# A change to a kernel

A Trainium2 kernel in raw Bass. Each change is traced through the code before it is run; then its result is given, and at the end why.

## The inputs

From the reference program:

~~~python
kernel_name = 'mk_early_fusion_d2_tok_img1024_r4_2afa81'
~~~

The reference program's inputs, by name, type and shape:

~~~text
x: float32 [8, 256, 256, 1]
txt: float32 [8, 32, 256]
L0_tok_Wa: float32 [1024, 1]
L0_tok_ba: float32 [1]
L0_tok_Wd1: float32 [3072, 3]
L0_tok_bd1: float32 [3]
L0_tok_Wd2: float32 [12288, 3]
L0_tok_bd2: float32 [3]
L0_tok_Wd3: float32 [49152, 3]
L0_tok_bd3: float32 [3]
L0_attn_Wq: float32 [256, 256]
L0_attn_bq: float32 [256]
L0_attn_Wk: float32 [256, 256]
L0_attn_bk: float32 [256]
L0_attn_Wv: float32 [256, 256]
L0_attn_bv: float32 [256]
L0_ffn_router_weight: float32 [8, 256]
L0_ffn_correction_bias: float32 [8]
L0_ffn_w_gate: float32 [8, 256, 128]
L0_ffn_w_up: float32 [8, 256, 128]
L0_ffn_w_down: float32 [8, 128, 256]
L0_ffn_sw_gate: float32 [256, 128]
L0_ffn_sw_up: float32 [256, 128]
L0_ffn_sw_down: float32 [128, 256]
L1_attn_Wq: float32 [256, 256]
L1_attn_bq: float32 [256]
L1_attn_Wk: float32 [64, 256]
L1_attn_bk: float32 [64]
L1_attn_Wv: float32 [64, 256]
L1_attn_bv: float32 [64]
L1_attn_Wo: float32 [256, 256]
L1_attn_bo: float32 [256]
L1_ffn_gate_w: float32 [8, 256]
L1_ffn_lb_bias: float32 [8]
L1_ffn_expert_gate_w: float32 [8, 128, 256]
L1_ffn_expert_up_w: float32 [8, 128, 256]
L1_ffn_expert_down_w: float32 [8, 256, 128]
L1_ffn_shared_gate_w: float32 [256, 256]
L1_ffn_shared_up_w: float32 [256, 256]
L1_ffn_shared_down_w: float32 [256, 256]
~~~

## The kernel

This version passes the check below. Parts that the changes do not touch are left out, as marked.

~~~python
from contextlib import ExitStack
import concourse.bass as bass
from concourse import mybir
ALU = mybir.AluOpType
ACT = mybir.ActivationFunctionType
# ... lines 6 to 11 stand in the diff
RG = P // IMGS
SIDE = 256
D = 256
KC = D // P
ROWS = SIDE // RG
TXT_T = 2
NT = ROWS + TXT_T
TOK = NT * P
POS = TOK // IMGS
GT = 3
NG = NT // GT
GW = GT * P
REST = NT - GT
NPW = 6
NE = 8
LN_EPS = 1e-5
# ... lines 28 to 44 left out
WCOLS = {0: (9 * KC * P, 9 * KC * P, 9 * D), 1: (10 * KC * P, 10 * KC * P, 10 * D)}
def wait(eng, sem, value):
    if isinstance(value, int) and value <= 0:
        return
    eng.wait_ge(sem, value)
class Own:
# ... lines 51 to 55 left out
    def settle(self):
        self.eng.wait_ge(self.sem, self.base + self.n)
    def loop(self, lo, hi, per, body):
        start = self.base + self.n
        with self.eng.Fori(lo, hi) as i:
            self.base, self.n = start + (i - lo) * per, 0
            body(i)
            assert self.n == per, (self.n, per)
        self.base, self.n = start + (hi - lo) * per, 0
def build(nc, A, out):
# ... lines 66 to 75 left out
    def keep(name, shape, dt=F32):
        size = 4
        for n in shape[1:]:
            size *= n
        t = at(name, shape, dt, top[0])
        top[0] += (size + 31) // 32 * 32
        return t
    h = keep("h", [P, NT, D])
    xTh = keep("xTh", [P, KC, TOK], F32R)
    xTl = keep("xTl", [P, KC, TOK], F32R)
    ident = keep("ident", [P, P])
    same_img = keep("same_img", [P, P])
    far_mask = keep("far_mask", [P, P])
    spread = keep("spread", [P, 2, P])
    halves = keep("halves", [P, 2])
    ones = keep("ones", [P, P])
    stats = keep("stats", [P, NT, 6])
# ... lines 93 to 98 stand in the diff
    bq1 = keep("bq1", [P, 3])
    bo1 = keep("bo1", [P, D])
    cb0 = keep("cb0", [P, NE])
    lb1 = keep("lb1", [P, NE])
    rw = [keep(f"rw{x}", [P, KC, NE]) for x in range(2)]
    rwh = [keep(f"rwh{x}", [P, KC, NE], F32R) for x in range(2)]
    rwl = [keep(f"rwl{x}", [P, KC, NE], F32R) for x in range(2)]
    cmb = keep("cmb", [P, NT, 10])
    R1 = top[0]
    o = [R1]
    def seq(name, shape, dt=F32, cur=o):
        size = 4
        for n in shape[1:]:
            size *= n
        t = at(name, shape, dt, cur[0])
        cur[0] += (size + 31) // 32 * 32
        return t
# ... lines 116 to 127 left out
    o[0] = max(o[0], R1 + 2 * 3 * 10 * D * 4 + 4 * sum(WCOLS[0]))
# ... lines 129 to 131 left out
    lg = seq("lg", [P, 10])
# ... lines 133 to 139 left out
    wb = [base0 + NT * D * 4]
    qkv_raw = seq("qkv_raw", [P, 3, KC, D], cur=wb)
    qkv_h = seq("qkv_h", [P, 3, KC, D], F32R, cur=wb)
    qkv_l = seq("qkv_l", [P, 3, KC, D], F32R, cur=wb)
    assert wb[0] <= base0 + NT * D * 4 + 2 * KC * TOK * 4
    FW = 3 * 10 * D * 4
    wk = [R1 + 3 * FW]
    xwh = seq("xwh", [P, KC, GW], F32R, cur=wk)
    xwl = seq("xwl", [P, KC, GW], F32R, cur=wk)
    xn = seq("xn", [P, GT, D], cur=wk)
    qT = seq("qT", [P, KC, GW], cur=wk)
    km2 = seq("km2", [P, KC, GW], cur=wk)
    qsq = seq("qsq", [P, KC, GW], cur=wk)
    ksq = seq("ksq", [P, KC, GW], cur=wk)
    qs = seq("qs", [P, GW], cur=wk)
    ks = seq("ks", [P, GW], cur=wk)
    v_sb = seq("v_sb", [P, GT, D], cur=wk)
# ... lines 157 to 164 left out
    assert wd0_at <= R1 + 2 * FW and R1 + 2 * FW + 4 * sum(WCOLS[0]) <= wd0_end
    for L in range(2):
        n = sum(WCOLS[L])
# ... lines 168 to 171 left out
    def w_part(t, L, part):
        ne = 9 + L
        a = sum(WCOLS[L][:part])
        v = t[:, a:a + WCOLS[L][part]]
        return v.rearrange("p (e k i) -> p e k i", e=ne, k=KC) if part < 2 else v.rearrange("p (e d) -> p e d", e=ne)
    fk = [R1 + 3 * FW]
    xnc = seq("xnc", [P, 2, GT, D], cur=fk)
# ... lines 179 to 182 left out
    t2 = seq("t2", [P, NT, NE], cur=fk)
    t3 = seq("t3", [P, NT, NE], cur=fk)
    tot = seq("tot", [P, 2 * NE], cur=fk)
    hk = [fk[0]]
    sg = seq("sg", [P, 2, GW], cur=hk)
# ... lines 188 to 193 stand in the diff
    PR = seq("PR", [P, (NRA + NRB) * 3, CW], cur=k1)
    VA = [seq(f"VA{p}", [P, NKT, NGQ, 32], cur=k1) for p in range(2)]
    qf = [seq(f"qf{p}", [P, 3, POS], cur=k1) for p in range(2)]
    qh = seq("qh", [P, 3, POS], F32R, cur=k1)
    ql = seq("ql", [P, 3, POS], F32R, cur=k1)
# ... lines 199 to 201 left out
    xn1 = at("xn1", [P, 2, GT, D], F32, k1[0])
# ... lines 203 to 209 left out
    ak = [max(k1[0], o[0], wk[0], hk[0])]
    recb = at("recb", [P, NGQ, POS], F32, ak[0])
    a1raw = seq("a1raw", [P, KC, 3 * P], cur=ak)
    lgT = seq("lgT", [NE, 2, GW], cur=ak)
    assert ak[0] - 4 * NGQ * POS >= max(k1[0], o[0], wk[0], hk[0])
    xnp = at("xnp", [P, 2, GT, D], F32, ak[0])
    a1h = seq("a1h", [P, KC, 3 * P], F32R, cur=ak)
    a1l = seq("a1l", [P, KC, 3 * P], F32R, cur=ak)
    wo = seq("wo", [P, NGQ // 2, D], cur=ak)
    assert 6 * D * 4 <= 2 * KC * 3 * P * 4
    PS = ctx.enter_context(nc.psum_tensor("PS", [P, 8, 512], F32))
# ... lines 221 to 225 left out
    S = {}
    def sem(name):
        if name not in S:
            S[name] = ctx.enter_context(nc.semaphore(name))
        return S[name]
    names = """d_x0 d_x1 t_det t_T t_ev t_acc d_txt d_const d_masks d_wd d_wD d_bias d_qkv d_small d_w0 d_w10 d_w11 d_a1 d_wo d_out
        dve_own act_own pool_own var_ready std_ready
        dots_ready dots_sum wex_in wex_ready wts_ready dsc_ready img_done
# ... lines 234 to 240 stand in the diff
    for n in names:
        sem(n)
    for c in "cep":
# ... lines 244 to 250 stand in the diff
    block = ctx.enter_context(nc.Block())
    def group_ps(bank):
        return PS[:, bank:bank + 2, :].rearrange("p b (t c) -> p (b t) c", t=2)[:, 0:GT, :]
    def img(t, i):
        return t.rearrange("p (j c) -> p j c", j=NT)[:, :, ds(i * RG, RG)]
# ... lines 256 to 278 left out
    def _(sp):
        for n in range(2):
            sp.dma_start(x_in[:, n * 8:n * 8 + 8, :], A["x"][:, n * 8:n * 8 + 8, :]).then_inc(s[f"d_x{n}"], 16)
        for n, t in enumerate((ident, same_img, far_mask)):
# ... lines 283 to 291 left out
        sp.dma_start(bv0[:, :], A["bv0"].broadcast_to([P, D])).then_inc(s["d_small"], 16)
        sp.dma_start(bq1[:, :], A["bq1"]).then_inc(s["d_small"], 16)
        sp.dma_start(bo1[:, :], A["bo1"].broadcast_to([P, D])).then_inc(s["d_small"], 16)
        sp.dma_start(cb0[:, :], A["cb0"].broadcast_to([P, NE])).then_inc(s["d_small"], 16)
        sp.dma_start(lb1[:, :], A["lb1"].broadcast_to([P, NE])).then_inc(s["d_small"], 16)
        for L in range(2):
# ... lines 298 to 321 left out
        sp.wait_ge(s["e_const"], 2)
# ... lines 323 to 344 left out
        half = sum(WCOLS[1]) // 2
        for n in range(2):
            sp.dma_start(W_raw[1][:, n * half:(n + 1) * half], A["w1"][:, n * half:(n + 1) * half]).then_inc(s[f"d_w1{n}"], 16)
        with sp.Fori(0, NG) as g:
            sp.wait_ge(s["f1_acc"], 10 * (g + 1))
            sp.dma_start(out[:, ds(g * GT, GT), :], h[:, ds(g * GT, GT), :]).then_inc(s["d_out"], 16)
        sp.wait_ge(s["d_out"], 16 * NG)
    @block.gpsimd
    def _(pool):
        own = Own(pool, s["pool_own"])
        nc.gpsimd.memset(ones[:, :], 1.0).then_inc(s["const_pool"], 1)
        nc.gpsimd.memset(unit[:, :], 1.0).then_inc(s["const_pool"], 1)
        nc.gpsimd.memset(cmb[:, :, :], 1.0).then_inc(s["const_pool"], 1)
        pool.wait_ge(s["const_pool"], 3)
        pool.wait_ge(s["qkv_hi"], 1)
        nc.gpsimd.tensor_tensor(qkv_l[:, :, :, :], qkv_raw[:, :, :, :], qkv_h[:, :, :, :].bitcast(F32), ALU.subtract).then_inc(s["qkv_split"], 1)
        pool.wait_ge(s["d_small"], 16 * 8)
        pool.wait_ge(s["qkv_hi"], 2)
        for L in range(2):
            nc.gpsimd.tensor_tensor(rwl[L][:, :, :], rw[L][:, :, :], rwh[L][:, :, :].bitcast(F32), ALU.subtract).then_inc(s["rw_split0"], 1)
        n0 = sum(WCOLS[0]) // NG
        def l0(i):
            pool.wait_ge(s["b_aqk"], 2 * i + 1)
            wait(pool, s["b_d2"], i)
            nc.gpsimd.tensor_tensor(qs[:, :], qsq[:, 0], qsq[:, 1], ALU.add)
            pool.wait_ge(s["b_aqk"], 2 * i + 2)
            nc.gpsimd.tensor_tensor(ks[:, :], ksq[:, 0], ksq[:, 1], ALU.add).then_inc(s["b_qs"], 1)
            pool.wait_ge(s["b_xn"], i + 1)
            for t in range(GT):
                nc.gpsimd.tensor_tensor(h[:, ds(i * GT + t, 1), :].squeeze(1), h[:, ds(i * GT + t, 1), :].squeeze(1), bv0[:, :], ALU.add).then_inc(s["b_hb"], 1)
            pool.wait_ge(s["w_hi0"], i + 1)
            nc.gpsimd.tensor_tensor(W_l[0][:, ds(i * n0, n0)], W_raw[0][:, ds(i * n0, n0)], W_h[0][:, ds(i * n0, n0)].bitcast(F32), ALU.subtract).then_inc(s["w_split0"], 1)
        l0(0)
        with pool.Fori(1, NG) as i:
            l0(i)
        pool.wait_ge(s["e_a1h"], 1)
        nc.gpsimd.tensor_tensor(a1l[:, :, :], a1raw[:, :, :], a1h[:, :, :].bitcast(F32), ALU.subtract).then_inc(s["e_a1"], 1)
        pool.wait_ge(s["f0_acc"], NG * 9)
        nc.gpsimd.memset(neg1[:, :], -1.0).then_inc(s["e_const"], 1)
        nc.gpsimd.memset(MX[:, :, :], 0.0).then_inc(s["e_const"], 1)
        def low_halves(i):
            for m in range(3):
# ... lines 387 to 389 left out
                nc.gpsimd.tensor_tensor(ql[:, m], qf[i % 2][:, m], qh[:, m].bitcast(F32), ALU.subtract).then_inc(s["e_split"], 1)
# ... lines 391 to 396 left out
            own(nc.gpsimd.memset(VA[p][0:KT, :, 1::2, 0:1], 1.0))
        own(nc.gpsimd.memset(recb[:, :, :], 0.0))
        own.settle()
        pool.sem_inc(s["e_const"], 1)
        low_halves(1)
# ... lines 402 to 408 stand in the diff
            pool.wait_ge(s["e_y"], i + 1)
            for q in range(NGQ // 2):
                nc.gpsimd.tensor_tensor(img(yT[:, q, :], i), recb[:, 2 * q, :].rearrange("p (j c) -> p j c", j=NT),
                                        recb[:, 2 * q + 1, :].rearrange("p (j c) -> p j c", j=NT), ALU.add).then_inc(s["e_yt"], 1)
        for it in range(1, IMGS + 3):
# ... lines 414 to 417 left out
            if 3 <= it < 6:
                for j in range((it - 3) * NG, (it - 2) * NG):
                    nc.gpsimd.tensor_tensor(h[:, j, :], h[:, j, :], bo1[:, :], ALU.add).then_inc(s["e_bo"], 1)
        pool.wait_ge(s["e_yl"], (NGQ + 2) * NLATE)
        n1 = sum(WCOLS[1]) // NG
        for g in range(NPW):
            z = slice(g * n1, g * n1 + n1)
            pool.wait_ge(s["w_hi1"], g + 1)
            nc.gpsimd.tensor_tensor(W_l[1][:, z], W_raw[1][:, z], W_h[1][:, z].bitcast(F32), ALU.subtract).then_inc(s["w_split1"], 1)
    @block.scalar
    def _(act):
        A_ = nc.scalar.activation
        for j in range(NCK // 4):
            act.wait_ge(s["t_T"], j + 1)
            A_(detT[:, j * 4 * P:(j + 1) * 4 * P], PS[:, j, :], ACT.Copy).then_inc(s["t_ev"], 1)
        act.wait_ge(s["d_qkv"], 16)
        A_(qkv_h[:, :, :, :], qkv_raw[:, :, :, :], ACT.Copy).then_inc(s["qkv_hi"], 1)
        act.wait_ge(s["d_small"], 16 * 8)
        A_(rwh[0][:, :, :], rw[0][:, :, :], ACT.Copy)
        A_(rwh[1][:, :, :], rw[1][:, :, :], ACT.Copy).then_inc(s["qkv_hi"], 1)
        act.wait_ge(s["wex_in"], 1)
        A_(wex[:, 0:9], wex[:, 0:9], ACT.Exp)
        A_(wex[:, 9:10], lg[:, 9:10], ACT.Exp, scale=-1.0).then_inc(s["wex_ready"], 1)
        act.wait_ge(s["wts_ready"], 1)
        for n in (2, 1, 0):
            c = 3 * (2 - n) + 2
            A_(dsc[n][:, :, :], det[n][:, 2], ACT.Copy, scale=wts[:, c:c + 1]).then_inc(s["dsc_ready"], 1)
        roots = [0]
        def std(a, n):
            roots[0] += 1
            act.wait_ge(s["var_ready"], roots[0])
            A_(rstd[:, a:a + n], mt[:, 0, a:a + n], ACT.Sqrt).then_inc(s["std_ready"], 1)
        std(0, GT)
        n0 = sum(WCOLS[0]) // NG
        def ln_hi(i):
            act.wait_ge(s["b_T"], i + 1)
            wait(act, s["b_v"], i)
            A_(xwh[:, :, :].rearrange("p k (t c) -> p t k c", t=GT), group_ps(2).rearrange("p t (k c) -> p t k c", k=KC), ACT.Copy).then_inc(s["b_hi"], 1)
        def l0(i, prev, cur, nxt):
            if cur:
                wait(act, s["b_qs"], i)
                act.wait_ge(s["b_dqk"], 2 * i + 1)
                A_(qsq[:, :, :], qT[:, :, :], ACT.Square).then_inc(s["b_aqk"], 1)
            if prev:
                act.wait_ge(s["b_pt"], i)
                wait(act, s["b_av"], i - 1)
                A_(PT[:, :, :], PS[:, 7, 0:GW].rearrange("p (t c) -> p t c", t=GT), ACT.Copy).then_inc(s["b_ptev"], 1)
            if cur:
                act.wait_ge(s["b_dqk"], 2 * i + 2)
                A_(ksq[:, :, :], km2[:, :, :], ACT.Square, scale=0.5).then_inc(s["b_aqk"], 1)
                act.wait_ge(s["b_v"], i + 1)
                wait(act, s["b_av"], i)
                A_(v_sb[:, :, :], group_ps(4), ACT.Copy).then_inc(s["b_vev"], 1)
            if nxt:
                ln_hi(i + 1)
            if cur:
                if isinstance(i, int) and i == 0:
                    act.wait_ge(s["d_w0"], 16)
                A_(W_h[0][:, ds(i * n0, n0)], W_raw[0][:, ds(i * n0, n0)], ACT.Copy).then_inc(s["w_hi0"], 1)
# ... lines 477 to 479 left out
                for t in range(GT):
                    ins = A_(Pm[:, t], dm[:, t], ACT.Exp, bias=hb[:, t:t + 1], scale=-0.5, accum_out=rs[:, t:t + 1])
                ins.then_inc(s["b_exp"], 1)
        ln_hi(0)
        std(GT, REST)
        l0(0, False, True, True)
        with act.Fori(1, NG - 1) as i:
# ... lines 487 to 489 left out
        std(0, REST)
        def high(c, g, bank):
            act.wait_ge(s[f"{c}_T"], g + 1)
            A_(xTh[:, :, ds(g * GW, GW)].rearrange("p k (t c) -> p t k c", t=GT), group_ps(bank).rearrange("p t (k c) -> p t k c", k=KC), ACT.Copy).then_inc(s[f"{c}_hi"], 1)
        def logits(L, g, b, bank):
            act.wait_ge(s[f"f{L}_lg"], g + 1)
            A_(lgT[:, b], PS[0:NE, bank, 0:GW], ACT.Copy).then_inc(s[f"f{L}_lgT"], 1)
        def prep(c, off, L=None):
            for g in range(NG):
                high(c, g, g % 2 * 2 + off)
                if g == 1:
                    std(REST, GT)
                if L is not None and g:
                    logits(L, g - 1, (g - 1) % 2, 6)
            if L is not None:
                logits(L, NG - 1, 1, 6)
        def sigmoid(L, bank):
            if L == 0:
                act.wait_ge(s["f0_lgt"], NG)
                A_(sc[:, :, :], PS[:, bank, 0:NT * NE].rearrange("p (j e) -> p j e", e=NE), ACT.Sigmoid).then_inc(s["f0_sig"], 1)
# ... lines 510 to 518 stand in the diff
                    act.wait_ge(s[f"f{L}_gu"], n + 1)
                    A_(sg[:, b], PS[:, b, 0:GW], ACT.Silu).then_inc(s[f"f{L}_silu"], 1)
# ... lines 521 to 528 stand in the diff
        A_(a1h[:, :, :], a1raw[:, :, :], ACT.Copy).then_inc(s["e_a1h"], 1)
# ... lines 530 to 537 stand in the diff
        def high_part(i, m):
            act.wait_ge(s["e_prev"], 3 * i + m + 1)
            if m == 0:
                wait(act, s["e_oh"], 16 * i)
                wait(act, s["e_split"], 3 * i)
            A_(qh[:, m], qf[i % 2][:, m], ACT.Copy).then_inc(s["e_hi3"], 1)
        def turn(it):
            for U in range(NU):
# ... lines 546 to 548 left out
                if U - 1 == VT_U and live(it, 1):
                    i = it - 1
                    if i == 0:
                        act.wait_ge(s["e_const"], 3)
                    act.wait_ge(s["e_vt"], i + 1)
                    wait(act, s["e_avt"], (i - 1) * NAV)
                    for kt in range(NKT):
                        ins = A_(VA[i % 2][0:KT, kt, :, :].rearrange("p (a x) (b d) -> p a (x b) d", x=2, b=2)[:, :, 0:4:3, :],
                                 PS[0:KT, 7, kt * P + 64:kt * P + P].rearrange("p (a b d) -> p a b d", a=2, b=2), ACT.Copy)
                    ins.then_inc(s["e_va"], 1)
                if live(it, 2):
# ... lines 560 to 567 left out
                    A_(PR[0:KT, ca:cb + 1:cb - ca, :], PS[0:KT, b:b + 2, 0:CW], ACT.Exp).then_inc(s["e_exp"], 1)
# ... lines 569 to 593 left out
        def y_raw(i, n):
            act.wait_ge(s["e_avt"], NAV * i + NKT * (n + 1))
            wait(act, s["e_y"], i - 2)
            A_(yr[i % 3][:, Y_G[n]], PS[:, 6, 0:POS], ACT.Copy).then_inc(s["e_yr"], 1)
# ... lines 598 to 605 left out
        n1 = sum(WCOLS[1]) // NG
        A_(unit[:, :], unit[:, :], ACT.Sqrt)
        for c in range(NG):
# ... lines 609 to 611 left out
            A_(W_h[1][:, z], W_raw[1][:, z], ACT.Copy).then_inc(s["w_hi1"], 1)
        std(0, NT)
# ... lines 614 to 619 left out
        experts(1, 3)
    @block.vector
    def _(dve):
        V = nc.vector
        own = Own(dve, s["dve_own"])
        roots = [0]
        def moments(a, n):
            z = slice(a, a + n)
            me, mo = stats[:, z, 1], stats[:, z, 4]
            own(V.tensor_tensor(mt[:, 0, z], me, mo, ALU.add))
            own(V.tensor_tensor(mt[:, 1, z], me, mo, ALU.subtract))
            own(V.tensor_tensor(mt[:, 2, z], stats[:, z, 2], stats[:, z, 5], ALU.add))
            own.settle()
            own(V.tensor_scalar(mv[:, z, 0], mt[:, 0, z], 0.5, None, ALU.mult))
            own(V.scalar_tensor_tensor(out=mt[:, 3, z], in0=mt[:, 1, z], scalar=0.25, in1=mt[:, 1, z], op0=ALU.mult, op1=ALU.mult))
            own.settle()
            own(V.scalar_tensor_tensor(out=mv[:, z, 1], in0=mt[:, 2, z], scalar=1.0 / D, in1=mt[:, 3, z], op0=ALU.mult, op1=ALU.add))
            own.settle()
            V.tensor_scalar(mt[:, 0, z], mv[:, z, 1], LN_EPS, None, ALU.add).then_inc(s["var_ready"], 1)
# ... lines 639 to 644 left out
        for n in range(NLV):
# ... lines 646 to 655 left out
            V.tensor_tensor(det[n][:, 0], lv[:, :, 0, :], lv[:, :, 1, :], ALU.subtract).then_inc(s["t_det"], 1)
            V.tensor_tensor(det[n][:, 1], hv[:, :, 0, :], hv[:, :, 1, :], ALU.add).then_inc(s["t_det"], 1)
            V.tensor_tensor(det[n][:, 2], hv[:, :, 0, :], hv[:, :, 1, :], ALU.subtract).then_inc(s["t_det"], 1)
            if n == NLV - 1:
                V.tensor_tensor(app[n], lv[:, :, 0, :], lv[:, :, 1, :], ALU.add).then_inc(s["t_det"], 1)
# ... lines 661 to 677 left out
        V.tensor_reduce(lg[:, :], dmul[:, :, :], AX_X, ALU.add).then_inc(s["dots_ready"], 1)
# ... lines 679 to 687 left out
        V.tensor_tensor(e3, l3, wmx[:, :].unsqueeze(2).broadcast_to([P, 3, 3]), ALU.subtract).then_inc(s["wex_in"], 1)
# ... lines 689 to 699 left out
        V.tensor_scalar(app[2], app[2], wts[:, 9:10], None, ALU.mult).then_inc(s["wts_ready"], 1)
        dve.wait_ge(s["wts_ready"], 1)
        for n in (2, 1, 0):
# ... lines 703 to 712 left out
            dst = app[n - 1][:, :, :] if n else h[:, 0:ROWS, :]
# ... lines 714 to 719 left out
        def bn(j, tile):
            return V.bn_stats(stats[:, ds(j, 1), :].squeeze(1), tile)
# ... lines 722 to 733 left out
        def ln_lo(i):
            dve.wait_ge(s["b_hi"], i + 1)
            V.tensor_tensor(xwl[:, :, :].rearrange("p k (t c) -> p t k c", t=GT), group_ps(2).rearrange("p t (k c) -> p t k c", k=KC),
                            xwh[:, :, :].rearrange("p k (t c) -> p t k c", t=GT).bitcast(F32), ALU.subtract).then_inc(s["b_x"], 1)
        def l0(i, prev, cur, nxt):
# ... lines 739 to 770 left out
            if cur:
# ... lines 772 to 778 left out
                V.tensor_scalar(hb[:, :], mn[:, :], 0.5, None, ALU.mult).then_inc(s["b_dm"], 1)
# ... lines 780 to 795 left out
        moments(0, REST)
# ... lines 797 to 800 left out
        def low(c, g, bank):
            dve.wait_ge(s[f"{c}_hi"], g + 1)
            V.tensor_tensor(xTl[:, :, ds(g * GW, GW)].rearrange("p k (t c) -> p t k c", t=GT), group_ps(bank).rearrange("p t (k c) -> p t k c", k=KC),
                            xTh[:, :, ds(g * GW, GW)].rearrange("p k (t c) -> p t k c", t=GT).bitcast(F32), ALU.subtract).then_inc(s[f"{c}_lo"], 1)
        def prep(c, buf, off):
            for g in range(NG):
                low(c, g, g % 2 * 2 + off)
                if g + 2 == NG - 1:
                    invert(REST, GT)
                if g + 2 < NG:
                    xn_(c, g + 2, buf[:, g % 2])
        def bias_logits():
            dve.wait_ge(s["f1_lgt"], NG)
            V.tensor_tensor(sc[:, :, :], PS[:, 7, 0:NT * NE].rearrange("p (j e) -> p j e", e=NE),
                            lb1[:, :].unsqueeze(1).broadcast_to([P, NT, NE]), ALU.add).then_inc(s["f1_lraw"], 1)
        def compare(L):
            if L == 0:
                dve.wait_ge(s["f0_sig"], 1)
                own(V.tensor_tensor(sv[:, :, :], sc[:, :, :], cb0[:, :].unsqueeze(1).broadcast_to([P, NT, NE]), ALU.add))
# ... lines 820 to 833 left out
                own(V.tensor_tensor(t1[:, :, 4:6], t3[:, :, 0:2], t3[:, :, 6:8], ALU.add))
# ... lines 835 to 838 left out
                own(V.tensor_tensor(sv[:, :, :].rearrange("p j (g q) -> p j g q", g=2), sv[:, :, :].rearrange("p j (g q) -> p j g q", g=2),
                                    t2[:, :, 4:6].unsqueeze(3).broadcast_to([P, NT, 2, 4]), ALU.mult))
# ... lines 841 to 850 left out
        def weigh(L):
            own(V.tensor_reduce(t1[:, :, :], ra[:, :, :, :], AX_X, ALU.add))
# ... lines 853 to 855 left out
            own(V.tensor_tensor(t3[:, :, :], t2[:, :, :], sc[:, :, :], ALU.mult))
            own.settle()
            own(V.tensor_reduce(t1[:, :, 0:1].squeeze(2), t3[:, :, :], AX_X, ALU.add))
            own.settle()
            own(V.tensor_scalar(t1[:, :, 1:2].squeeze(2), t1[:, :, 0:1].squeeze(2), (1e-20, 1e-8)[L], None, ALU.add))
            own.settle()
            own(V.reciprocal(t1[:, :, 2:3].squeeze(2), t1[:, :, 1:2].squeeze(2)))
            own.settle()
            rcp = t1[:, :, 2:3].broadcast_to([P, NT, NE])
            if L == 0:
                own(V.tensor_tensor(cmb[:, :, 0:NE], t3[:, :, :], rcp, ALU.mult))
                own.settle()
                return
            own(V.tensor_tensor(sv[:, :, :], t3[:, :, :], rcp, ALU.mult))
            own.settle()
            own(V.tensor_reduce(tot[:, 0:NE], t2[:, :, :].rearrange("p j e -> p e j"), AX_X, ALU.add))
            own(V.tensor_reduce(tot[:, NE:2 * NE], sv[:, :, :].rearrange("p j e -> p e j"), AX_X, ALU.add))
            own.settle()
            dve.sem_inc(s["f1_tot"], 1)
        def average():
# ... lines 876 to 880 left out
            own(V.tensor_tensor(t1[:, 2, :], PS[:, 7, NE:2 * NE], t1[:, 1, :], ALU.mult))
            own.settle()
            own(V.tensor_tensor(cmb[:, :, 0:NE], t2[:, :, :], t1[:, 2:3, :].broadcast_to([P, NT, NE]), ALU.mult))
            own.settle()
        def experts(L, gu, before_last=None):
            ne = 9 + L
            per = gu * ne
            def gated(n, k):
                b = k % 2
                dve.wait_ge(s[f"f{L}_silu"], n + 1)
                wait(dve, s[f"f{L}_ah"], n - 1)
                V.tensor_tensor(aa[:, b], sg[:, b], PS[:, 2 + b, 0:GW], ALU.mult).then_inc(s[f"f{L}_mul"], 1)
            def low(n, k):
                b = k % 2
# ... lines 895 to 903 stand in the diff
                wait(dve, s[f"f{L}_acc"], n)
                for t in range(GT):
                    hj = h[:, ds(g * GT + t, 1), :].squeeze(1)
                    ins = V.scalar_tensor_tensor(out=hj, in0=PS[:, b + t // 2, (t % 2) * D:(t % 2) * D + D],
                                                 scalar=cmb[:, ds(g * GT + t, 1), e:e + 1].squeeze(1), in1=hj, op0=ALU.mult, op1=ALU.add)
                ins.then_inc(s[f"f{L}_acc"], 1)
            def body(r, first=False):
                for k in range(per):
                    n = r * per + k
                    if first and k == 0:
                        compare(L)
                    gated(n, k)
                    if first and k == 1 and L == 1:
                        average()
                    low(n, k)
# ... lines 919 to 932 stand in the diff
            dve.wait_ge(s[f"f{L}_acc"], NG * ne)
        def ahead(c, buf):
            invert(0, REST)
            xn_(c, 0, buf[:, 0])
            xn_(c, 1, buf[:, 1])
        ahead("c", xnc)
        l0(NG, True, False, False)
# ... lines 940 to 955 stand in the diff
            if m == 2:
                wait(dve, s["e_vt"], i - 1)
            V.tensor_scalar(qf[i % 2][:, m], PS[:, project_bank(i, m), 0:POS], bq1[:, m:m + 1], (0.25, 0.25, 1.0)[m], ALU.add, ALU.mult).then_inc(s["e_prev"], 1)
        def turn(it):
            for U in range(NU):
                k, c = s_at(U)
                if live(it, k):
                    i, hf = it - k, c // (NSH // 2)
                    dve.wait_ge(s["e_s"], NSH * i + c + 1)
                    if i == 0 and c == 0:
                        dve.wait_ge(s["e_const"], 2)
# ... lines 967 to 972 left out
                for i, b in maxima_at(it, U):
# ... lines 974 to 977 left out
                    V.tensor_tensor(Ml[:, b], PS[0:NSH, 7, 0:P], Mh[:, b].bitcast(F32), ALU.subtract).then_inc(s["e_msplit"], 1)
# ... lines 979 to 983 left out
                for c in late_at(it, U):
# ... lines 985 to 993 left out
                    V.scalar_tensor_tensor(out=b, in0=yr[i % 3][:, g], scalar=halves[:, g % 2:g % 2 + 1], in1=b, op0=ALU.mult, op1=ALU.mult)\
                        .then_inc(s["e_yl"], 1)
                    if g % 2:
                        a = (qf[0][:, 0], qf[0][:, 2])[g // 2]
                        dve.wait_ge(s["e_yl"], late_done(c) - 1)
                        V.tensor_tensor(img(yT[:, g // 2, :], i), a.rearrange("p (j c) -> p j c", j=NT), b.rearrange("p (j c) -> p j c", j=NT), ALU.add)\
# ... lines 1000 to 1004 left out
        dve.wait_ge(s["e_bo"], NT)
        dve.wait_ge(s["e_pr"], 3 * IMGS)
        def residual(g):
            z = slice(g * GT, g * GT + GT)
            dve.wait_ge(s["g_wo"], g + 1)
            V.tensor_tensor(h[:, z, :], group_ps(2 * (g % 3)), h[:, z, :], ALU.add).then_inc(s["g_res"], 1)
            dve.wait_ge(s["g_res"], g + 1)
            for t in range(GT):
                own(bn(g * GT + t, h[:, g * GT + t, :]))
        def low_weights(c):
            z = slice(c * n1, c * n1 + n1)
            dve.wait_ge(s["w_hi1"], c + 1)
            V.tensor_tensor(W_l[1][:, z], W_raw[1][:, z], W_h[1][:, z].bitcast(F32), ALU.subtract).then_inc(s["w_split1"], 1)
# ... lines 1018 to 1023 left out
        moments(0, NT)
        n1 = sum(WCOLS[1]) // NG
# ... lines 1026 to 1035 left out
        experts(1, 3)
    @block.tensor
    def _(pe):
# ... lines 1039 to 1046 left out
        def warm_up(n):
            for _ in range(n):
                M(PS[:, 6, 0:GW].rearrange("p (t c) -> p t c", t=GT), ones[:, :], same_img[:, :].unsqueeze(1).broadcast_to([P, GT, P]), start=True, stop=True)
        def det_transposes(j):
# ... lines 1051 to 1053 left out
            for c in range(4 * j, 4 * j + 4):
                at_ = flat[0][:, c * P:c * P + P] if c < n0 else flat[1][:, (c - n0) * P:(c - n0) * P + P] if c < n0 + n1 \
# ... lines 1056 to 1058 left out
        def det_dots(j):
            pe.wait_ge(s["t_ev"], j + 1)
            n0, n1 = (sizes[0] - ND) // P, sizes[1] // P
            for c in range(4 * j, 4 * j + 4):
                a, first, last = (96, 0, n0 - 1) if c < n0 else (48, n0, n0 + n1 - 1) if c < n0 + n1 else (0, n0 + n1, n0 + n1 + 1)
# ... lines 1064 to 1075 left out
        M(PS[:, 7, 0:10], same_img[:, :], lg[:, :], start=True, stop=True).then_inc(s["dots_sum"], 1)
        def transposes(i):
            pe.wait_ge(s["b_xn"], i + 1)
            wait(pe, s["b_dqk"], 2 * i)
            for t in range(GT):
                for k in range(KC):
                    c = (t % 2) * D + k * P
                    ins = nc.tensor.transpose(PS[:, 2 + t // 2, c:c + P], xn[:, t, k * P:k * P + P], ident[:, :])
            ins.then_inc(s["b_T"], 1)
        def l0(i, prev, cur, nxt):
            if cur:
                pe.wait_ge(s["b_x"], i + 1)
                wait(pe, s["b_res"], i - 1)
                for m in range(4):
                    c = (m % 2) * P
                    ins = split3(PS[:, m, 0:GW], [(qkv_h[:, m // 2, k, c:c + P], qkv_l[:, m // 2, k, c:c + P], xwh[:, k], xwl[:, k]) for k in range(KC)])
                ins.then_inc(s["b_qk"], 1)
            if prev:
                pe.wait_ge(s["b_exp"], i)
                for t in range(GT):
                    ins = nc.tensor.transpose(PS[:, 7, t * P:t * P + P], Pm[:, t], ident[:, :])
                ins.then_inc(s["b_pt"], 1)
            if cur:
                wait(pe, s["b_vev"], i)
                for t in range(GT):
                    ins = split3(PS[:, 4 + t // 2, (t % 2) * D:(t % 2) * D + D],
                                 [(xwh[:, k, t * P:t * P + P], xwl[:, k, t * P:t * P + P], qkv_h[:, 2, k], qkv_l[:, 2, k]) for k in range(KC)])
                ins.then_inc(s["b_v"], 1)
            if prev:
# ... lines 1105 to 1108 left out
                for t in range(GT):
                    ins = M(PS[:, t // 2, (t % 2) * D:(t % 2) * D + D], PT[:, t], v_sb[:, t], start=True, stop=True)
# ... lines 1111 to 1131 left out
        with pe.Fori(2, NG - 1) as i:
# ... lines 1133 to 1135 left out
        def transpose_group(c, g, buf, bank):
            pe.wait_ge(s[f"{c}_xn"], g + 1)
            for t in range(GT):
                for k in range(KC):
                    at_ = (t % 2) * D + k * P
                    ins = nc.tensor.transpose(PS[:, bank + t // 2, at_:at_ + P], buf[:, t, k * P:k * P + P], ident[:, :])
            ins.then_inc(s[f"{c}_T"], 1)
        def router(L, c, g, bank):
# ... lines 1144 to 1146 left out
            split3(PS[0:NE, bank, 0:GW], [(rwh[L][:, k], rwl[L][:, k], xTh[:, k, ds(g * GW, GW)], xTl[:, k, ds(g * GW, GW)]) for k in range(KC)])\
                .then_inc(s[f"f{L}_lg"], 1)
        def router_back(L, g, b, bank):
            pe.wait_ge(s[f"f{L}_lgT"], g + 1)
            for t in range(GT):
                c = (g * GT + t) * NE
                ins = nc.tensor.transpose(PS[:, bank, c:c + NE], lgT[:, b, t * P:t * P + P], ident[0:NE, 0:NE])
            ins.then_inc(s[f"f{L}_lgt"], 1)
        def prep(c, buf, off, L):
            for g in range(NG):
                if g > 1:
                    pe.wait_ge(s[f"{c}_lo"], g - 1)
                transpose_group(c, g, buf[:, g % 2], g % 2 * 2 + off)
                if g:
                    router(L, c, g - 1, 6)
                if g > 1:
                    router_back(L, g - 2, g % 2, 7)
            router(L, c, NG - 1, 6)
            router_back(L, NG - 2, 0, 7)
            router_back(L, NG - 1, 1, 7)
# ... lines 1167 to 1182 stand in the diff
            Gh, Gl = w_part(W_h[L], L, 0), w_part(W_l[L], L, 0)
            Uh, Ul = w_part(W_h[L], L, 1), w_part(W_l[L], L, 1)
            Dh, Dl = w_part(W_h[L], L, 2), w_part(W_l[L], L, 2)
            def gate_up(n, g, e, k):
                b = k % 2
                wait(pe, s[f"f{L}_mul"], n - 1)
                xs = [(xTh[:, c, ds(g * GW, GW)], xTl[:, c, ds(g * GW, GW)]) for c in range(KC)]
                split3(PS[:, b, 0:GW], [(Gh[:, e, c], Gl[:, e, c], *xs[c]) for c in range(KC)])
                split3(PS[:, 2 + b, 0:GW], [(Uh[:, e, c], Ul[:, e, c], *xs[c]) for c in range(KC)]).then_inc(s[f"f{L}_gu"], 1)
            def down(n, e, k):
                b = k % 2
                pe.wait_ge(s[f"f{L}_al"], n + 1)
                wait(pe, s[f"f{L}_acc"], n - 1)
                for t in range(GT):
                    c = slice(t * P, t * P + P)
                    ins = split3(PS[:, 4 + 2 * b + t // 2, (t % 2) * D:(t % 2) * D + D], [(ah[:, b, c], al[:, b, c], Dh[:, e], Dl[:, e])])
                ins.then_inc(s[f"f{L}_dn"], 1)
            def body(r, first=False):
                for k in range(per):
                    n = r * per + k
                    gate_up(n, r * gu + k // ne, k % ne, k)
# ... lines 1204 to 1209 stand in the diff
            with pe.Fori(1, NG // gu) as r:
                body(r)
            down(NG * ne - 1, ne - 1, per - 1)
        pe.wait_ge(s["rw_split0"], 2)
# ... lines 1214 to 1220 stand in the diff
                wait(pe, s[last[0][0]], last[0][1])
        def project(i, m):
            bank = project_bank(i, m)
            if i > 1:
                wait_misc()
                last[0] = ("e_prev", 3 * i + m + 1)
            split3(PS[:, bank, 0:POS].rearrange("p (j c) -> p j c", j=NT),
                   [(a1h[:, k, m * P:m * P + P], a1l[:, k, m * P:m * P + P], img(xTh[:, k, :], i), img(xTl[:, k, :], i)) for k in range(KC)]).then_inc(s["e_pr"], 1)
# ... lines 1229 to 1242 left out
        def values(i, n, kt):
# ... lines 1244 to 1246 left out
            if n == 0 and kt == 0:
                pe.wait_ge(s["e_va"], i + 1)
                pe.wait_ge(s["e_const"], 4)
# ... lines 1250 to 1257 left out
        def keep_busy(n, bank=6):
            for _ in range(n):
                M(PS[:, bank, 0:GW], xTh[:, 0, 0:P], xTh[:, 1, 0:GW], start=True, stop=True)
        def turn(it):
            for U in range(NU):
# ... lines 1263 to 1291 left out
                if U == VT_U and live(it, 1):
                    pe.wait_ge(s["e_prev"], 3 * it)
                    wait_misc()
                    for kt in range(NKT):
                        ins = nc.tensor.transpose(PS[0:KT, 7, kt * P:kt * P + P], qf[(it - 1) % 2][:, 2, kt * KT:kt * KT + KT], ident[:, :])
# ... lines 1297 to 1306 left out
                for i, b in maxima_at(it, U):
                    pe.wait_ge(s["e_mx"], NSH * i + NSH // 2 * (b + 1))
                    wait_misc()
                    nc.tensor.transpose(PS[:, 7, 0:P], MX[:, b], ident[:, :]).then_inc(s["e_mT"], 1)
                    last[0] = ("e_msplit", 2 * i + b + 1)
                if it >= IMGS - 1:
                    if late_busy(it, U):
# ... lines 1314 to 1321 stand in the diff
        warm_up(WARM)
        last[0] = ("e_prev", 6)
        for it in range(1, IMGS + 3):
            turn(it)
        warm_up(6)
        pe.wait_ge(s["e_yt"], NGQ // 2 * (IMGS - NLATE))
        pe.wait_ge(s["e_yl"], (NGQ + 2) * NLATE)
        def out_project(g):
            wait(pe, s["g_res"], g - 2)
            for t in range(GT):
                j = g * GT + t
                b = 2 * (g % 3) + t // 2
                for q in range(NGQ // 2):
                    ins = M(PS[:, b, (t % 2) * D:(t % 2) * D + D], yT[:, q, j * P:j * P + P], wo[:, q, :], start=(q == 0), stop=(q == NGQ // 2 - 1))
# ... lines 1336 to 1354 left out
        pe.wait_ge(s["w_split1"], NG)
        experts(1, 3)
    ctx.close()
PR_U = [7, 12, 16]
VT_U = 8
# ... lines 1360 to 1366 stand in the diff
WARM = 10
Y_G = [0, 2, 1, 3]
AV_U = [9, 10, 11, 13, 14, 15, 18, 19, 20, 22, 23, 24]
def s_at(U):
    c = S_LEAD + U
# ... lines 1372 to 1409 left out
def kernel(x, txt, L0_tok_Wa, L0_tok_ba, L0_tok_Wd1, L0_tok_bd1, L0_tok_Wd2, L0_tok_bd2, L0_tok_Wd3, L0_tok_bd3,
# ... lines 1411 to 1422 left out
    arr["txt"] = f(txt).reshape(IMGS, TXT_T, RG, D).transpose(0, 2, 1, 3).reshape(P, TXT_T, D)
# ... lines 1424 to 1446 left out
    def rows_in(w):
        return w.reshape(KC, P, w.shape[-1]).transpose(1, 0, 2)
# ... lines 1449 to 1456 left out
    def ffn(gate, up, down):
        ge = lambda w: w.reshape(w.shape[0], KC, P, P).transpose(2, 0, 1, 3).reshape(P, -1)
# ... lines 1459 to 1462 left out
    two = lambda w: w.reshape(2, P, D)
    arr["w1"] = ffn(np.concatenate([f(L1_ffn_expert_gate_w), two(f(L1_ffn_shared_gate_w))]).transpose(0, 2, 1),
                    np.concatenate([f(L1_ffn_expert_up_w), two(f(L1_ffn_shared_up_w))]).transpose(0, 2, 1),
                    np.concatenate([f(L1_ffn_expert_down_w), f(L1_ffn_shared_down_w).reshape(D, 2, P).transpose(1, 0, 2)]).transpose(0, 2, 1))
# ... lines 1467 to 1470 left out
    ins, A = {}, {}
# ... lines 1472 to 1482 left out
~~~

## The check

Each version is built for the chip and then run in the instruction-level simulator with its race detector on. The run must end, and the outputs must be finite and agree with the reference within bounds. A version can fail by a data race, a semaphore race, a deadlock, NaN or inf, wrong values, a read of memory that it has not written, or a refusal by the build. The simulator fills memory that was never written with NaN and refuses most reads of bytes that still belong to an earlier tile. The race detector takes semaphore waits and drains, with what follows from them, as order. Queue order serves between TensorE's matmuls and transposes, except in the row-tile case below; on another engine it does not order a compute instruction's write after an earlier compute instruction's read, whatever the distance. It also counts as data races, when nothing orders them, two engines on one PSUM bank and 32-partition quadrant, reads included; two matmuls from different row tiles of one tiling mode into one bank and quadrant; and two Pool instructions in which different Q7 cores both read or both write the same 16 partitions, the cores being counted from each operand's start partition. A wait on an engine's compute instruction covers its earlier compute instructions. Most reads of SBUF or PSUM bytes last written under another tensor's name are refused, padding included.

## Change 1, to the kernel above

~~~diff
--- before.py
+++ after.py
@@ -6,6 +6,7 @@
 AX_X = mybir.AxisListType.X
 F32 = mybir.dt.float32
 F32R = mybir.dt.float32r
+I32 = mybir.dt.int32
 ds = bass.ds
 P = 128
 IMGS = 8
@@ -93,6 +94,10 @@
     mv = keep("mv", [P, NT, 2])
     mt = keep("mt", [P, 4, NT])
     rstd = keep("rstd", [P, NT])
+    gst = keep("gst", [P, GT, 6])
+    gm = keep("gm", [P, 6, GT])
+    gbits = keep("gbits", [P, 1, GT], I32)
+    grs = keep("grs", [P, GT])
     unit = keep("unit", [P, 1])
     bqk0 = keep("bqk0", [P, 4])
     bv0 = keep("bv0", [P, D])
@@ -188,6 +193,7 @@
     aa = seq("aa", [P, 2, GW], cur=hk)
     ah = seq("ah", [P, 2, GW], F32R, cur=hk)
     al = seq("al", [P, 2, GW], F32R, cur=hk)
+    xT = seq("xT", [P, GT, KC, P], cur=hk)
     k1 = [R1]
     QS = [seq(f"QS{p}", [P, NGQ // 2 * HQ], F32R, cur=k1) for p in range(NQB)]
     KS = [seq(f"KS{p}", [P, NGQ // 2 * POS], F32R, cur=k1) for p in range(NQB)]
@@ -234,7 +240,7 @@
         const_pool qkv_hi qkv_split rw_split0 rw_split1
         b_xn b_T b_hi b_x b_qk b_dqk b_aqk b_qs b_hb b_v b_vev b_d2 b_dm b_exp b_pt b_ptev b_av b_res
         w_hi0 w_split0 w_hi1 w_split1
-        e_const e_a1h e_a1 e_bo
+        e_const e_a1h e_a1 e_bo e_xt e_xc e_th e_tl
         e_pr e_prev e_split e_oh e_ol e_q0 e_in0 e_in1 e_in2 e_in3 e_vt e_va e_s e_mx e_mT e_msplit e_mout e_min0 e_min1
         e_st e_exp e_avt e_yr e_so e_sums e_ro e_rb e_rec e_y e_yt e_sb e_yl e_hi3
         g_wo g_res""".split()
@@ -244,7 +250,7 @@
         for n in ("xn", "T", "hi", "lo"):
             sem(f"{c}_{n}")
     for L in range(2):
-        for n in ("lg", "lgT", "lgt", "st", "sig", "lraw", "tot", "sum", "cmb", "gu", "silu", "mul", "ah", "al", "dn", "acc"):
+        for n in ("lg", "lgT", "lgt", "sig", "lraw", "tot", "sum", "cmb", "gu", "silu", "mul", "ah", "al", "dn", "acc"):
             sem(f"f{L}_{n}")
     assert len(S) < 200, len(S)
     s = S
@@ -402,7 +408,8 @@
         pool.wait_ge(s["e_split"], 6)
         nc.gpsimd.memset(PR[KT:P, :, :], 0.0).then_inc(s["e_const"], 1)
         pool.wait_ge(s["e_const"], 4)
-        pool.wait_ge(s["e_xn"], NG)
+        pool.wait_ge(s["e_xt"], GT * (NG - 1))
+        pool.wait_ge(s["e_xn"], 1)
         def divide(i):
             pool.wait_ge(s["e_rb"], 16 * 2 * HPG * (i + 1))
             nc.gpsimd.tensor_tensor(recb[:, :, :], yr[i % 3][:, :, :], recb[:, :, :], ALU.mult).then_inc(s["e_y"], 1)
@@ -510,9 +517,13 @@
             else:
                 act.wait_ge(s["f1_lraw"], 1)
                 A_(sc[:, :, :], sc[:, :, :], ACT.Sigmoid).then_inc(s["f1_sig"], 1)
+        def tile_high(g, t):
+            j = g * GT + t
+            act.wait_ge(s["e_xc"], j + 1)
+            A_(xTh[:, :, ds(j * P, P)], xT[:, t], ACT.Copy).then_inc(s["e_th"], 1)
         def experts(L, gu):
             ne = 9 + L
-            def body(r):
+            def body(r, first=False):
                 for k in range(gu * ne):
                     n = r * (gu * ne) + k
                     b = k % 2
@@ -521,8 +532,11 @@
                     act.wait_ge(s[f"f{L}_mul"], n + 1)
                     wait(act, s[f"f{L}_dn"], n - 1)
                     A_(ah[:, b], aa[:, b], ACT.Copy).then_inc(s[f"f{L}_ah"], 1)
+                    q = (k - 1) % ne
+                    if L == 0 and not (first and k <= ne) and HIGH_Q <= q < HIGH_Q + GT:
+                        tile_high(r * gu + (k - 1) // ne - 1, q - HIGH_Q)
             turns = NG // gu
-            body(0)
+            body(0, True)
             with act.Fori(1, turns) as r:
                 body(r)
         act.wait_ge(s["d_a1"], 16)
@@ -530,8 +544,9 @@
         prep("c", 2, 0)
         sigmoid(0, 7)
         experts(0, 2)
-        std(0, REST)
-        prep("e", 0)
+        tile_high(NG - 2, 2)
+        act.wait_ge(s["e_T"], 1)
+        A_(xTh[:, :, REST * P:].rearrange("p k (t c) -> p t k c", t=GT), group_ps(0).rearrange("p t (k c) -> p t k c", k=KC), ACT.Copy).then_inc(s["e_hi"], 1)
         def ring_free(G, ring, a):
             if G >= ring:
                 act.wait_ge(s["e_avt"], values_done(G - ring, a))
@@ -895,9 +910,6 @@
                 dve.wait_ge(s[f"f{L}_ah"], n + 1)
                 wait(dve, s[f"f{L}_dn"], n - 1)
                 V.tensor_tensor(al[:, b], aa[:, b], ah[:, b].bitcast(F32), ALU.subtract).then_inc(s[f"f{L}_al"], 1)
-            def tile_stats(n, g, t):
-                dve.wait_ge(s["f0_acc"], n + 1 - t)
-                bn(g * GT + t, h[:, ds(g * GT + t, 1), :].squeeze(1)).then_inc(s["f0_st"], 1)
             def accumulate(n, g, e, k):
                 b = 4 + 2 * (k % 2)
                 dve.wait_ge(s[f"f{L}_dn"], n + 1)
@@ -919,14 +931,21 @@
                     if first and k == 0:
                         weigh(L)
                     g = r * gu + (k - 1) // ne
+                    q = (k - 1) % ne
+                    ahead_of = L == 0 and not (first and k <= ne)
+                    if ahead_of and q:
+                        next_rows(g - 1, q, n, (k - 1) % 2)
                     if not first or k >= 1:
-                        accumulate(n - 1, g, (k - 1) % ne, (k - 1) % per)
-                    if L == 0 and (k - 1) % ne < GT and (not first or k >= 1 + ne):
-                        tile_stats(n - 2, g - 1, (k - 1) % ne)
+                        accumulate(n - 1, g, q, (k - 1) % per)
+                    if ahead_of and not q:
+                        next_rows(g - 1, 0)
             assert per % 2 == 0
             body(0, True)
-            with dve.Fori(1, NG // gu) as r:
-                body(r)
+            if L == 0:
+                own.loop(1, NG // gu, ROW_OPS * gu, body)
+            else:
+                with dve.Fori(1, NG // gu) as r:
+                    body(r)
             if before_last is not None:
                 before_last()
             accumulate(NG * ne - 1, NG - 1, ne - 1, per - 1)
@@ -940,16 +959,78 @@
         own.settle()
         moments(REST, GT)
         prep("c", xnc, 2)
-        def before_last():
-            dve.wait_ge(s["f0_st"], REST)
-            moments(0, REST)
-            ahead("e", xn1)
-        experts(0, 2, before_last)
+        def tile_bn(g, t):
+            own(V.bn_stats(gst[:, t], h[:, ds(g * GT + t, 1), :].squeeze(1)))
+        def row_sums():
+            own(V.tensor_tensor(gm[:, 0], gst[:, :, 1], gst[:, :, 4], ALU.add))
+            own(V.tensor_tensor(gm[:, 1], gst[:, :, 1], gst[:, :, 4], ALU.subtract))
+            own(V.tensor_tensor(gm[:, 2], gst[:, :, 2], gst[:, :, 5], ALU.add))
+        def row_roots():
+            own.settle()
+            own(V.tensor_scalar(gm[:, 3], gm[:, 0], 0.5, None, ALU.mult))
+            own(V.scalar_tensor_tensor(out=gm[:, 4], in0=gm[:, 1], scalar=0.25, in1=gm[:, 1], op0=ALU.mult, op1=ALU.mult))
+            own.settle()
+            own(V.scalar_tensor_tensor(out=gm[:, 5], in0=gm[:, 2], scalar=1.0 / D, in1=gm[:, 4], op0=ALU.mult, op1=ALU.add))
+            own.settle()
+            own(V.tensor_scalar(gm[:, 0], gm[:, 5], LN_EPS, None, ALU.add))
+            own.settle()
+            own(V.tensor_scalar(gbits[:, 0], gm[:, 0].bitcast(I32), 1, None, ALU.logical_shift_right))
+            own.settle()
+            own(V.tensor_scalar(grs[:, :].bitcast(I32), gbits[:, 0], -1, 0x5f3759df, ALU.mult, ALU.add))
+            own.settle()
+        def newton():
+            own(V.scalar_tensor_tensor(out=gm[:, 1], in0=grs[:, :], scalar=-0.5, in1=grs[:, :], op0=ALU.mult, op1=ALU.mult))
+            own.settle()
+            own(V.tensor_tensor(gm[:, 2], gm[:, 1], gm[:, 0], ALU.mult))
+            own.settle()
+            own(V.scalar_tensor_tensor(out=grs[:, :], in0=gm[:, 2], scalar=1.5, in1=grs[:, :], op0=ALU.add, op1=ALU.mult))
+            own.settle()
+        def tile_rows(dst, g, t):
+            return V.tensor_scalar(dst[:, 0, t], h[:, ds(g * GT + t, 1), :].squeeze(1), gm[:, 3, t:t + 1], grs[:, t:t + 1], ALU.subtract, ALU.mult)
+        def tile_copy(g, t, n, b):
+            dve.wait_ge(s["f0_dn"], n)
+            V.tensor_copy(xT[:, t], PS[:, 5 + 2 * b, D:2 * D].rearrange("p (k c) -> p k c", k=KC)).then_inc(s["e_xc"], 1)
+        def tile_low(g, t):
+            j = g * GT + t
+            dve.wait_ge(s["e_th"], j + 1)
+            V.tensor_tensor(xTl[:, :, ds(j * P, P)], xT[:, t], xTh[:, :, ds(j * P, P)].bitcast(F32), ALU.subtract).then_inc(s["e_tl"], 1)
+        def next_rows(g, q, n=None, b=None):
+            if q == 0:
+                tile_bn(g, 0)
+                tile_bn(g, 1)
+            if q == 1:
+                tile_bn(g, 2)
+                own.settle()
+                row_sums()
+            if q == 2:
+                row_roots()
+            if q == 3:
+                newton()
+                newton()
+            if q == 4:
+                newton()
+            if q in (4, 5, 6):
+                tile_rows(xnc, g, q - 4).then_inc(s["e_xt"], 1)
+            if q in (5, 6, 7):
+                tile_copy(g, q - 5, n, b)
+            if q in (7, 8):
+                tile_low(g, q - 7)
+            if q == 8:
+                tile_low(g, 2)
+        experts(0, 2, lambda: next_rows(NG - 2, 8))
         for t in range(GT):
-            own(bn(REST + t, h[:, REST + t, :]))
+            tile_bn(NG - 1, t)
         own.settle()
-        moments(REST, GT)
-        prep("e", xn1, 0)
+        row_sums()
+        row_roots()
+        for _ in range(3):
+            newton()
+        for t in range(GT):
+            ins = tile_rows(xn1, NG - 1, t)
+        ins.then_inc(s["e_xn"], 1)
+        dve.wait_ge(s["e_hi"], 1)
+        V.tensor_tensor(xTl[:, :, REST * P:].rearrange("p k (t c) -> p t k c", t=GT), group_ps(0).rearrange("p t (k c) -> p t k c", k=KC),
+                        xTh[:, :, REST * P:].rearrange("p k (t c) -> p t k c", t=GT).bitcast(F32), ALU.subtract).then_inc(s["e_lo"], 1)
         def query_rows(i, m):
             dve.wait_ge(s["e_pr"], 3 * i + m + 1)
             wait(dve, s["e_split"], 3 * (i - 1))
@@ -1167,16 +1248,22 @@
         def keep_warm(n):
             for _ in range(n):
                 M(PS[:, 4, 0:GW], a1h[:, 0, 0:P], a1h[:, 1, :], start=True, stop=True)
-        def rows_for_images():
+        def last_rows():
             pe.wait_ge(s["e_a1h"], 1)
             pe.wait_ge(s["f0_acc"], NG * 9 - 1)
-            keep_warm(12)
-            for g in range(NG):
-                if g > 1:
-                    pe.wait_ge(s["e_lo"], g - 1)
-                transpose_group("e", g, xn1[:, g % 2], g % 2 * 2)
-                if g:
-                    keep_warm(WARM_E[g - 1])
+            keep_warm(WARM_E[0])
+            pe.wait_ge(s["e_xn"], 1)
+            for t in range(GT):
+                for k in range(KC):
+                    at_ = (t % 2) * D + k * P
+                    ins = nc.tensor.transpose(PS[:, t // 2, at_:at_ + P], xn1[:, 0, t, k * P:k * P + P], ident[:, :])
+            ins.then_inc(s["e_T"], 1)
+            keep_warm(WARM_E[1])
+        def tile_transposes(g, t, n, b):
+            wait(pe, s["f0_acc"], n - 1)
+            pe.wait_ge(s["e_xt"], g * GT + t + 1)
+            for k in range(KC):
+                nc.tensor.transpose(PS[:, 5 + 2 * b, D + k * P:D + k * P + P], xnc[:, 0, t, k * P:k * P + P], ident[:, :])
         def experts(L, gu):
             ne = 9 + L
             per = gu * ne
@@ -1204,6 +1291,9 @@
                     if L == 1 and first and k == 2:
                         pe.wait_ge(s["f1_tot"], 1)
                         M(PS[:, 7, 0:2 * NE], ones[:, :], tot[:, :], start=True, stop=True).then_inc(s["f1_sum"], 1)
+                    q = (k - 1) % ne
+                    if L == 0 and not (first and k <= ne) and q in (5, 6, 7):
+                        tile_transposes(r * gu + (k - 1) // ne - 1, q - 5, n - 1, (k - 1) % 2)
                     if not first or k >= 1:
                         down(n - 1, (k - 1) % ne, (k - 1) % per)
             body(0, True)
@@ -1214,7 +1304,7 @@
         prep("c", xnc, 2, 0)
         pe.wait_ge(s["w_split0"], NG)
         experts(0, 2)
-        rows_for_images()
+        last_rows()
         last = [None]
         def wait_misc():
             if last[0] is not None:
@@ -1314,8 +1404,9 @@
                         wait_misc()
                     keep_busy(late_busy(it, U), 7)
         pe.wait_ge(s["e_a1"], 1)
-        pe.wait_ge(s["e_lo"], NG)
-        pe.wait_ge(s["e_hi"], NG)
+        pe.wait_ge(s["e_tl"], GT * (NG - 1))
+        pe.wait_ge(s["e_lo"], 1)
+        pe.wait_ge(s["e_hi"], 1)
         for m in range(6):
             project(m // 3, m % 3)
         pe.wait_ge(s["e_prev"], 6)
@@ -1360,7 +1451,9 @@
 MT_U = [11, 3]
 SUM_U, SM_U, REC_U, RO_U, RB_U = [9, 10], 14, 16, 17, list(range(4, 12))
 WARM_P = 12
-WARM_E = [22, 5, 5, 5, 9]
+WARM_E = [28, 9]
+HIGH_Q = 6
+ROW_OPS = 21
 S_LEAD = -2
 NLATE = 2
 LATE = [(0, 4), (0, 7), (0, 10), (0, 13), (0, 16), (1, 0), (1, 4), (1, 8)]
~~~

### Trace

1. Hunks in order.
- I32 alias.
- Four kept tiles: gst, gm, gbits, grs (256 bytes together).
- xT [P,3,2,128], 3072 bytes, on the hk cursor after al.
- Semaphores e_xt, e_xc, e_th, e_tl added; f{L}_st dropped.
- Pool waits e_xt 15 and e_xn 1 instead of e_xn 6.
- ACT: tile_high inside experts; std(0, REST) and prep("e") replaced by tile_high(4, 2) and one copy.
- DVE: tile_stats gone, next_rows in experts, own.loop, new tail.
- PE: last_rows, tile_transposes into bank 5+2b, columns 256..511.
- PE project waits e_tl 15, e_lo 1, e_hi 1.
- Constants WARM_E, HIGH_Q=6, ROW_OPS=21.

2. Numbers: NT=18, GT=3, NG=6, GW=384, REST=15. Layer 0 has ne=9, gu=2, per=18, so bodies r=0,1,2 and steps n=0..53.

3. Does `assert self.n == per` hold in own.loop? Own ops per group: q=0 two bn; q=1 one bn and three sums; q=2 six (mean, square, var, eps, shift, seed); q=3 six; q=4 three. That is 2+4+6+6+3 = 21. Body r=1: k=0 has q=8, k=1..9 has q=0..8, k=10..17 has q=0..7, so each of q=0..4 occurs twice: 42 = ROW_OPS*gu. The first body does k=10..17 only, 21 ops outside the loop, and own.loop starts from `self.base + self.n`.

4. Which groups? DVE at k=0 of r: g = 2r-1, next_rows(2r-2, 8). At k=1..9: group 2r-1. At k=10..17: group 2r. Body 0 gives group 0, q 0..7; the last k=17 gives group 4, q=7; `lambda: next_rows(NG - 2, 8)` finishes it. PE and ACT use `r * gu + (k - 1) // ne - 1`, the same. ACT at k=17 of r=2 does tile 1 and `tile_high(NG - 2, 2)` follows. All fifteen tiles come out once, in order.

5. Is h of group g-1 complete at tile_bn? q=0 runs after accumulate(9g), which has `wait(dve, s[f"f{L}_acc"], n)` with n=9g, so accumulate 9g-1 has completed. Same-engine read after write is thus waited for, as the Trainium skill's VectorE page requires.

6. Row arithmetic hazards on DVE. Each dependent pair has own.settle between: bn, settle, sums, settle, gm3 and gm4, settle, gm5, settle, gm0, settle, gbits, settle, grs, settle. The rewrite of gm[:, 0] comes two settles after its read by gm3. Newton settles after every op. tile_rows reads gm3 and grs without own; the next rewrite is at the next group's q=2, after q=1's settle on bn ops issued later than tile_rows, and a wait covers earlier instructions.

7. Legality and value of the seed. The shift has int32 in and out; the Trainium skill (DVE scalar operands) says logical shifts are exact on the 32-bit lane and an immediate is a raw pattern there. How the builder encodes the Python 1 is not printed. The multiply and add go through fp32: gbits is about 5e8, rounding is at most about 64 units in a pattern near 1.1e9, harmless to a seed with 3.4 % error. Newton: -0.5*y*y, times x, plus 1.5, times y; three rounds give about 2e-3, 5e-6, then fp32 rounding. Mean and variance match moments().

8. PSUM: what else is in bank 5+2b? down(n) writes t=0,1 into bank 4+2b and t=2 into 5+2b columns 0..255; columns 256..511 are free. Does the following down with start clear the transposed data? The PSUM page says first_mm clears bits, not data, over the bank. The transposes do not accumulate later, so the data survives.

9. Could DVE still read the bank? At step n, PE runs tile_transposes(..., n-1, (k-1)%2), waiting f0_acc >= n-2, hence accumulate(n-3), the last reader of that parity. The q=5 tile_copy precedes accumulate(n5-1); q=7 has n7=n5+2 and waits f0_acc >= n5, covering it. Meanwhile PE writes the other parity or banks 0..3. down(n+1) of the same parity waits f0_acc n, which again covers the copy.

10. Is the data there for tile_copy? It waits f0_dn >= n, meaning down(n-1), issued after the transposes on PE. Parity: DVE passes (k-1)%2, PE the same; per is even.

11. Deadlock around this? Take n=15 (q=5): PE does gate_up(15), then waits e_xt 1, incremented by DVE at n=14 (q=4) without a new PE wait. Then down(14) waits al 15, low(14), earlier on DVE. DVE at 15 passes gated and low, then waits f0_dn 15. At n=16 ACT does ah(16), after mul 17, so e_xc 1 is already met; DVE at n=17 waits e_th 1. At q=8 DVE waits for tile 2's high, which ACT issues right after ah of that step. For the tail, ACT leaves its loop after ah(53) and runs tile_high(4,2), so the lambda's e_th 15 comes.

12. xnc and xT reuse. tile_rows of the next group overwrites xnc[:, 0, t] after DVE's f0_dn wait, which covers the transposes. Group 0 follows prep's transposes, far earlier on PE. tile_copy overwrites xT[:, t] after tile_low, which waited on tile_high; next group's settles cover tile_low itself.

13. xTh/xTl overwritten under gate_up? ACT writes columns of group g-1 while PE works on g. ACT has waited f0_gu for a step of group g, so gate_up(9g-1) is complete. DVE follows through e_th.

14. Tail. f0_acc >= 53 frees bank 4 for keep_warm; accumulate(53) reads 6 and 7. e_xn increments on the last tile_rows; e_T, e_hi, e_lo chain banks 0,1 and xTh columns 1920..2303. e_hi covers the earlier e_th copies. project waits e_tl 15 and both last signals.

15. Removed waits: ACT loses two std calls; DVE loses moments(0,REST), invert(0,REST), moments(REST,GT) and prep's invert. Both sides drop two, so var_ready and std_ready still agree. The Pool's later writes of h and of the shared region sit behind e_xn, which covers all DVE reads of h. `f0_st` has no printed use left.

16. Memory: xT lies before ak, which takes max(..., hk[0]); xT's bytes are written by tile_copy before ACT reads. The full total cannot be formed from printed lines; growth is at most about 3.3 KB. Pool memsets after f0_acc 54 follow tile_low, issued before accumulate(53).

17. Weighing: no fault found. The riskiest new access is the transpose into the free half of bank 5+2b, closed by `wait(pe, s["f0_acc"], n - 1)` and `dve.wait_ge(s["f0_dn"], n)`. Residual risk lies in the integer immediates and in space. The forecast is a pass.

Verdict before the run: it passes the check (chance of passing: 84 in 100).

### Result

The version passed the check. It also gave the right result on a Trainium2 chip.

## Why change 1 passed

A near version failed with a data race:

~~~text
PsumBankConflict: PSUM bank conflict (core 0): DVE READ(PS) and the earlier PE WRITE(PS) both use PSUM bank 5, partitions 0-31, and nothing orders them: the earlier instruction is PE instruction #860 and engine DVE is only synchronized with PE instructions through #851.
Prior Instruction I-6036 :  PE Matmult out=[dt.float32@PS_set+2560:[[4096, 128], [1, 256]]] in=[dt.float32r@W0l_127_set+5888:[[6912, 128], [1, 256]], dt.float32r@ah_142_set+256:[[768, 128], [1, 128]]] start_tensor_calc=False stop_tensor_calc=True tile_size=(128, 128) tile_position=(0, 0)  update:S[f0_dn]++1
[cut]
~~~

From that version to this one (the hunks that bear on the fault; 3 others are left out):

~~~diff
--- before.py
+++ after.py
@@ -241,5 +241,5 @@
         b_xn b_T b_hi b_x b_qk b_dqk b_aqk b_qs b_hb b_v b_vev b_d2 b_dm b_exp b_pt b_ptev b_av b_res
         w_hi0 w_split0 w_hi1 w_split1
-        e_const e_a1h e_a1 e_bo e_xt e_tt e_xc e_th e_tl
+        e_const e_a1h e_a1 e_bo e_xt e_xc e_th e_tl
         e_pr e_prev e_split e_oh e_ol e_q0 e_in0 e_in1 e_in2 e_in3 e_vt e_va e_s e_mx e_mT e_msplit e_mout e_min0 e_min1
         e_st e_exp e_avt e_yr e_so e_sums e_ro e_rb e_rec e_y e_yt e_sb e_yl e_hi3
@@ -933,10 +934,10 @@
                     q = (k - 1) % ne
                     ahead_of = L == 0 and not (first and k <= ne)
-                    if ahead_of:
-                        if q == 0:
-                            dve.wait_ge(s["f0_acc"], n - 1)
-                        next_rows(g - 1, q, (k - 1) % per % 2)
+                    if ahead_of and q:
+                        next_rows(g - 1, q, n, (k - 1) % 2)
                     if not first or k >= 1:
                         accumulate(n - 1, g, q, (k - 1) % per)
+                    if ahead_of and not q:
+                        next_rows(g - 1, 0)
             assert per % 2 == 0
             body(0, True)
@@ -985,8 +986,8 @@
             own(V.scalar_tensor_tensor(out=grs[:, :], in0=gm[:, 2], scalar=1.5, in1=grs[:, :], op0=ALU.add, op1=ALU.mult))
             own.settle()
-        def tile_rows(g, t):
-            return V.tensor_scalar(xnc[:, 0, t], h[:, ds(g * GT + t, 1), :].squeeze(1), gm[:, 3, t:t + 1], grs[:, t:t + 1], ALU.subtract, ALU.mult)
-        def tile_copy(g, t, b):
-            dve.wait_ge(s["e_tt"], g * GT + t + 1)
+        def tile_rows(dst, g, t):
+            return V.tensor_scalar(dst[:, 0, t], h[:, ds(g * GT + t, 1), :].squeeze(1), gm[:, 3, t:t + 1], grs[:, t:t + 1], ALU.subtract, ALU.mult)
+        def tile_copy(g, t, n, b):
+            dve.wait_ge(s["f0_dn"], n)
             V.tensor_copy(xT[:, t], PS[:, 5 + 2 * b, D:2 * D].rearrange("p (k c) -> p k c", k=KC)).then_inc(s["e_xc"], 1)
         def tile_low(g, t):
@@ -994,5 +995,5 @@
             dve.wait_ge(s["e_th"], j + 1)
             V.tensor_tensor(xTl[:, :, ds(j * P, P)], xT[:, t], xTh[:, :, ds(j * P, P)].bitcast(F32), ALU.subtract).then_inc(s["e_tl"], 1)
-        def next_rows(g, q, b):
+        def next_rows(g, q, n=None, b=None):
             if q == 0:
                 tile_bn(g, 0)
@@ -1010,12 +1011,12 @@
                 newton()
             if q in (4, 5, 6):
-                tile_rows(g, q - 4).then_inc(s["e_xt"], 1)
+                tile_rows(xnc, g, q - 4).then_inc(s["e_xt"], 1)
             if q in (5, 6, 7):
-                tile_copy(g, q - 5, b)
+                tile_copy(g, q - 5, n, b)
             if q in (7, 8):
                 tile_low(g, q - 7)
             if q == 8:
                 tile_low(g, 2)
-        experts(0, 2, lambda: next_rows(NG - 2, 8, 1))
+        experts(0, 2, lambda: next_rows(NG - 2, 8))
         for t in range(GT):
             tile_bn(NG - 1, t)
@@ -1263,6 +1264,5 @@
             pe.wait_ge(s["e_xt"], g * GT + t + 1)
             for k in range(KC):
-                ins = nc.tensor.transpose(PS[:, 5 + 2 * b, D + k * P:D + k * P + P], xnc[:, 0, t, k * P:k * P + P], ident[:, :])
-            ins.then_inc(s["e_tt"], 1)
+                nc.tensor.transpose(PS[:, 5 + 2 * b, D + k * P:D + k * P + P], xnc[:, 0, t, k * P:k * P + P], ident[:, :])
         def experts(L, gu):
             ne = 9 + L
~~~

The tightest place is bank 5+2b. `tile_transposes` fills its columns 256 to 511, and `down` then writes tile t=2 into columns 0 to 255 of the same bank. DVE's `tile_copy` reads the upper half. The columns are disjoint, but the check counts a bank by 32-partition quadrant, and the Trainium skill's PSUM page says disjoint columns still collide. So, as that `down` does not wait for the copy, the copy has to follow that `down` as well as the transposes.

`dve.wait_ge(s["f0_dn"], n)` does this: it needs the last matmul of `down(n - 1)`, issued after the transposes. The next same-parity `down` waits for `f0_acc`, whose accumulate DVE issues after the copy.

The near version waited on `e_tt`, raised by the transposes alone. In the message the PE write is at +2560 (bank 5, column 0), reads `ah` at +256 (t=2, b=0) and updates `f0_dn`. Its weight offset 5888 is 4608 + 5·256, expert 5, which fits `down(14)` at n=15, the first tile copied. DVE was synchronized through #851, nine instructions short of #860; that fits three tiles of three matmuls, though `split3`'s body is left out. The DVE read is not named; of the printed DVE reads of bank 5 in `experts`, `accumulate` waits for `f0_dn` first, which leaves `tile_copy`.

The trace in hindsight. The forecast was right. Steps 8 to 10 decided it: step 8 places `down`'s t=2 in the same bank, step 9 orders the reuse through `f0_acc`, and step 10 reads the `f0_dn` wait correctly, though it treats that wait as arrival of data and never says that `down(n-1)` itself would collide with the copy. Recounted: 21 own operations a group, 42 a looped body, 256 bytes of kept tiles, 3328 in all.

Step 7 left the encoding of the integer immediates open and step 16 the space total; the passing build and run settle both for this kernel.

To carry over. When a second result is placed in the free half of a PSUM bank, check that its reader on another engine waits for every TensorE write into that bank and quadrant that does not itself wait for the reader, not merely for the write of the bytes it reads.
